# A change to a kernel

A Trainium2 kernel in Tile for eight cores. Each change is traced through the code before it is run; then its result is given, and at the end why.

## The inputs

From the reference program:

~~~python
kernel_name = 'mk_vit_tower_d1_tok_img1024_r4_9f3988'
~~~

The reference program's inputs, by name, type and shape, before any split over the cores:

~~~text
x: bfloat16 [4, 512, 256, 4]
L0_tok_weight: bfloat16 [256, 4]
L0_tok_weighted_sum: bfloat16 [256, 256]
L0_attn_W_qkv: bfloat16 [256, 768]
L0_attn_b_qkv: bfloat16 [768]
L0_attn_W_proj: bfloat16 [256, 256]
L0_attn_b_proj: bfloat16 [256]
L0_ffn_Wr: bfloat16 [256, 8]
L0_ffn_br: bfloat16 [8]
L0_ffn_W1: bfloat16 [8, 256, 1024]
L0_ffn_b1: bfloat16 [8, 1024]
L0_ffn_W2: bfloat16 [8, 1024, 256]
L0_ffn_b2: bfloat16 [8, 256]
~~~

## The kernel

This version passes the check below.

~~~python
import contextlib
import numpy as np
import ml_dtypes
from concourse import mybir
import concourse.bass as bass
from concourse.kernels.custom_comms import mesh
F = mybir.dt.float32
B = mybir.dt.bfloat16
I32 = mybir.dt.int32
AF = mybir.ActivationFunctionType
OP = mybir.AluOpType
AX = mybir.AxisListType
GROUPS = [list(range(8))]
BF = ml_dtypes.bfloat16
def input_shard_spec():
    return {"x": (("core_a", "core_b"), None, None, None)}
def _slopes():
    s = np.array([2.0 ** (-0.5 * (i + 1)) for i in range(16)], np.float32)
    return s.astype(BF).astype(np.float32)
def _constants():
    sl = _slopes()
    iloc = np.arange(256, dtype=np.float32)
    qc = np.zeros((2, 128, 4, 256), np.float32)
    kc = np.zeros((128, 4, 512), np.float32)
    for h in range(16):
        t, r = h // 4, 32 * (h % 4)
        for par in range(2):
            qc[par, r + 16, t, 128:] = sl[h]
            qc[par, r + 17, t, 128:] = -iloc[128:]
            qc[par, r + 18, t, :] = par * sl[h]
            qc[par, r + 19, t, :] = -iloc * par
        kc[r + 16, t, 0:128] = iloc[:128]
        kc[r + 17, t, 0:128] = sl[h]
        kc[r + 18, t, 256:] = iloc - 256
        kc[r + 19, t, 256:] = sl[h]
    p = np.arange(128)
    tri = np.minimum(p[None, :] - p[:, None], 0).astype(np.float32)
    slopes = np.array([2.0 ** (-0.5 * (i + 1)) for i in range(16)])
    decay = np.exp(slopes[None, :, None] * np.minimum(p[:, None, None] - p[None, None, :], 0)).astype(np.float32)
    eye = np.eye(128, dtype=np.float32)
    upper = (p[:, None] < p[None, :]).astype(np.float32)
    iota1 = np.broadcast_to(np.arange(1, 257, dtype=np.float32), (128, 256))
    misc = np.concatenate([eye, tri, upper, iota1], axis=1)
    pmask = np.zeros((8, 128, 8), np.float32)
    for r in range(8):
        pmask[r, :, :r] = 1.0
    onehot = np.zeros((8, 8, 256), np.float32)
    for e in range(8):
        onehot[e, e, :] = 1.0
    return qc, kc, decay, misc, pmask, onehot
def kernel(tc, ins, outs):
    nc = tc.nc
    qc_np, kc_np, se_np, misc_np, pmask_np, oh_np = _constants()
    qc_d = nc.inline_tensor(qc_np.astype(BF), name="c_qc")
    kc_d = nc.inline_tensor(kc_np.astype(BF), name="c_kc")
    se_d = nc.inline_tensor(se_np.astype(BF), name="c_se")
    misc_d = nc.inline_tensor(misc_np.astype(BF), name="c_misc")
    pmask_d = nc.inline_tensor(pmask_np, name="c_pmask")
    oh_d = nc.inline_tensor(oh_np.astype(BF), name="c_oh")
    xin = ins["x"][:, :, :, :].rearrange("b t i d -> (b t) (i d)")
    with (
        tc.tile_pool(name="sb", bufs=1) as sb,
        tc.tile_pool(name="wk", bufs=2) as wk,
        nc.allow_non_contiguous_dma(reason="small bias vectors"),
        contextlib.ExitStack() as phase,
    ):
        pbig = phase.enter_context(tc.tile_pool(name="pbig", bufs=2, space=bass.MemoryType.PSUM))
        psm = phase.enter_context(tc.tile_pool(name="psm", bufs=2, space=bass.MemoryType.PSUM))
        pacc = phase.enter_context(tc.tile_pool(name="pacc", bufs=2, space=bass.MemoryType.PSUM))
        def big(shape, dt=F):
            return pbig.tile(shape, dt, name="big", tag="big")
        def sm(shape, dt=F):
            return psm.tile(shape, dt, name="sm", tag="sm")
        def acc(shape, dt=F):
            return pacc.tile(shape, dt, name="acc", tag="acc")
        ET = mybir.EngineType
        pid = nc.sync.partition_id()
        half = pid % 2
        identt = sb.tile([128, 128], B, name="identt")
        wsb = sb.tile([128, 2, 256], B, name="wsb")
        wsm = sb.tile([128, 2, 4], B, name="wsm")
        xs = [sb.tile([128, 2, 1024], B, name=f"x{hf}") for hf in range(2)]
        wqkv = sb.tile([128, 2, 768], B, name="wqkv")
        qc = sb.tile([128, 4, 256], B, name="qc")
        kc = sb.tile([128, 4, 512], B, name="kc")
        decay = sb.tile([128, 16, 128], B, name="decay")
        misc = sb.tile([128, 640], B, name="misc")
        bv = sb.tile([128, 2], B, name="bv")
        wproj = sb.tile([128, 2, 256], B, name="wproj")
        bproj = sb.tile([1, 256], B, name="bproj")
        bpc = sb.tile([128, 2], B, name="bpc")
        br = sb.tile([128, 8], B, name="br")
        wr = sb.tile([128, 2, 8], B, name="wr")
        pmask = sb.tile([128, 8], F, name="pmask")
        b1p = sb.tile([128, 1024], B, name="b1p")
        b2p = sb.tile([128, 256], B, name="b2p")
        ohp = sb.tile([128, 8, 256], B, name="ohp")
        w1 = [sb.tile([128, 2, 1024], B, name=f"w1_{e}") for e in range(8)]
        w2 = [sb.tile([128, 8, 256], B, name=f"w2_{e}") for e in range(8)]
        bqkv = ins["L0_attn_b_qkv"]
        junk = sb.tile([128, 512], B, name="junk")
        brow = sb.tile([1, 2, 16, 32], B, name="brow")
        quarter = sb.tile([1, 2], B, name="quarter")
        nc.vector.memset(junk[:], 0.0)
        nc.vector.memset(brow[:], 0.0)
        nc.vector.memset(quarter[:, 0:1], 0.25)
        nc.vector.memset(quarter[:, 1:2], 1.0)
        wqk = sb.tile([128, 2, 2, 16, 32], B, name="wqk")
        nc.gpsimd.memset(wqk[:], 0.0)
        with tc.manual_schedule(engines={ET.SP}):
            nc.scalar.dma_start(out=identt[:], in_=misc_d[:, 0:128])
            nc.scalar.dma_start(out=wsb[:], in_=ins["L0_tok_weighted_sum"][:, :].rearrange("(b p) i -> p b i", p=128))
            nc.scalar.dma_start(out=wsm[:], in_=ins["L0_tok_weight"][:, :].rearrange("(b p) d -> p b d", p=128))
            for t in range(2):
                nc.sync.dma_start(out=xs[0][:, t, :], in_=xin[bass.ds(half * 256 + t * 128, 128), :])
            nc.sync.dma_start(out=xs[1][:], in_=xin[bass.ds((1 - half) * 256, 256), :].rearrange("(t p) f -> p t f", p=128))
            nc.scalar.dma_start(out=wqkv[:], in_=ins["L0_attn_W_qkv"][:, :].rearrange("(b p) f -> p b f", p=128))
            nc.sync.dma_start(out=qc[:], in_=qc_d[bass.ds(half, 1), :, :, :].rearrange("o p t q -> p (o t) q"))
            nc.scalar.dma_start(out=brow[:, :, :, 0:16], in_=bqkv[0:512].rearrange("(o w h d) -> o w h d", o=1, w=2, d=16))
            nc.sync.dma_start(out=kc[:], in_=kc_d[:, :, :])
            nc.sync.dma_start(out=bv[:], in_=bqkv[512:768].rearrange("(b p) -> p b", p=128))
            nc.sync.dma_start(out=decay[:], in_=se_d[:, :, :])
            nc.sync.dma_start(out=misc[:, 128:640], in_=misc_d[:, 128:640])
            nc.sync.dma_start(out=wproj[:], in_=ins["L0_attn_W_proj"][:, :].rearrange("(b p) f -> p b f", p=128))
            nc.sync.dma_start(out=bproj[:], in_=ins["L0_attn_b_proj"][:].rearrange("(o c) -> o c", o=1))
            nc.sync.dma_start(out=bpc[:], in_=ins["L0_attn_b_proj"][:].rearrange("(b p) -> p b", p=128))
            nc.sync.dma_start(out=br[:], in_=ins["L0_ffn_br"][:].partition_broadcast(128))
            nc.sync.dma_start(out=wr[:], in_=ins["L0_ffn_Wr"][:, :].rearrange("(b p) e -> p b e", p=128))
            nc.sync.dma_start(out=pmask[:], in_=pmask_d[bass.ds(pid, 1), :, :].rearrange("o p r -> (o p) r"))
            for e in range(8):
                nc.sync.dma_start(out=w1[e][:], in_=ins["L0_ffn_W1"][e, :, :].rearrange("(k p) h -> p k h", p=128))
                nc.sync.dma_start(out=w2[e][:], in_=ins["L0_ffn_W2"][e, :, :].rearrange("(k p) h -> p k h", p=128))
        ident = identt[:]
        upper = misc[:, 256:384]
        iota1 = misc[:, 384:640]
        dg = sb.tile([128, 2, 4, 128], B, name="dg")
        wsmf = sb.tile([128, 2, 4], F, name="wsmf")
        wt_hi = sb.tile([128, 2, 4, 256], B, name="wt_hi")
        wt_lo = sb.tile([128, 2, 4, 256], B, name="wt_lo")
        va = sb.tile([128, 4, 16, 17], B, name="va")
        mhalf = sb.tile([128, 2], F, name="mhalf")
        bqkf = sb.tile([128, 2, 4], F, name="bqkf")
        hnT = sb.tile([128, 2, 512], B, name="hnT")
        hres = sb.tile([128, 2, 256], F, name="hres")
        qa = sb.tile([128, 4, 256], B, name="qa")
        ka = sb.tile([128, 4, 512], B, name="ka")
        wflat = wqk[:].rearrange("p c w h d -> p c w (h d)")
        wbb = sb.tile([128, 2, 128], B, name="wbb")
        oT = sb.tile([128, 2, 768], B, name="oT")
        SW = sb.tile([128, 2, 768], B, name="SW")
        ones = sb.tile([128, 128], B, name="ones")
        avg = sb.tile([128, 128], B, name="avg")
        wrc = sb.tile([128, 2, 8], F, name="wrc")
        wrs = sb.tile([128, 2, 2, 8], B, name="wrs")
        wpT = sb.tile([128, 2, 256], B, name="wpT")
        wpr = sb.tile([128, 2, 8], F, name="wpr")
        wprs = sb.tile([128, 2, 2, 8], B, name="wprs")
        wts_ = sb.tile([128, 2, 2, 4, 8], B, name="wts_")
        wtr = sb.tile([128, 2, 4, 8], F, name="wtr")
        wtrs = sb.tile([128, 2, 2, 4, 8], B, name="wtrs")
        lres = sb.tile([128, 2, 8], F, name="lres")
        def token_weights(ib, ob, ps):
            nc.tensor.matmul(ps, wsb[:, ob, ib * 128:(ib + 1) * 128], dg[:, ob], start=True, stop=True)
            return wt_hi[:, ib, :, ob * 128:(ob + 1) * 128], wt_lo[:, ib, :, ob * 128:(ob + 1) * 128]
        xT = {}
        def turn_x(hf, t, copy):
            xp = (sm if hf == 0 else acc)([128, 8, 128], B)
            for ib in range(2):
                for d in range(4):
                    src = xs[hf][:, t, :].rearrange("p (b i d) -> p b i d", b=2, d=4)[:, ib, :, d]
                    nc.tensor.transpose(xp[:, ib * 4 + d, :], src, ident)
            xT[hf, t] = sb.tile([128, 8, 128], B, name=f"xT{hf}{t}")
            copy(xT[hf, t][:], xp[:])
        hps, hns = {}, {}
        stat = {}
        def tokens(hf, t, pool):
            hp = pool([128, 256])
            hps[hf, t] = hp
            for c in range(8):
                nc.tensor.matmul(hp[:], xT[hf, t][:, c, :], wt_hi[:, c // 4, c % 4, :], start=(c == 0), stop=(c == 7), skip_group_check=True)
        def moments(hf, t):
            hp = hps[hf, t]
            st = wk.tile([128, 6], F, name="st")
            mv = wk.tile([128, 2], F, name="mv")
            rstd = wk.tile([128, 1], F, name="rstd")
            nc.vector.bn_stats(st[:], hp[:])
            nc.vector.bn_aggr(mv[:], st[:])
            nc.vector.tensor_scalar(rstd[:], mv[:, 1:2], 1e-5, None, op0=OP.add)
            nc.gpsimd.tensor_tensor(rstd[:], rstd[:], mhalf[:, 0:1], op=OP.pow)
            stat[hf, t] = mv, rstd
        def normal(hf, t):
            hp, (mv, rstd) = hps[hf, t], stat[hf, t]
            hn = wk.tile([128, 256], B, name="hn")
            nc.vector.tensor_scalar(hn[:], hp[:], mv[:, 0:1], rstd[:], op0=OP.subtract, op1=OP.mult)
            hns[hf, t] = hn
        def turn_h(hf, t):
            tp = (big if hf == 0 else sm)([128, 2, 128], B)
            for cb in range(2):
                nc.tensor.transpose(tp[:, cb, :], hns[hf, t][:, cb * 128:(cb + 1) * 128], ident)
            c0 = hf * 256 + t * 128
            nc.vector.tensor_copy(hnT[:, :, c0:c0 + 128], tp[:])
        def queries(t, pool=sm):
            ps = pool([128, 256])
            for cb in range(2):
                nc.tensor.matmul(ps[:], wflat[:, cb, 0, t * 128:(t + 1) * 128], hnT[:, cb, 0:256], start=(cb == 0), stop=(cb == 1))
            nc.vector.scalar_tensor_tensor(qa[:, t, :], ps[:], bqkf[:, 0, t:t + 1], qc[:, t, :], op0=OP.add, op1=OP.add)
        def keys(hf, t, pool=sm):
            ps = pool([128, 256])
            cs = slice(hf * 256, hf * 256 + 256)
            for cb in range(2):
                nc.tensor.matmul(ps[:], wflat[:, cb, 1, t * 128:(t + 1) * 128], hnT[:, cb, cs], start=(cb == 0), stop=(cb == 1))
            nc.vector.scalar_tensor_tensor(ka[:, t, cs], ps[:], bqkf[:, 1, t:t + 1], kc[:, t, cs], op0=OP.add, op1=OP.add)
        def values(hf):
            ps = sm([128, 2, 256])
            for t in range(2):
                for cb in range(2):
                    c0 = hf * 256 + t * 128
                    nc.tensor.matmul(ps[:, t, :], hnT[:, cb, c0:c0 + 128], wqkv[:, cb, 512:768], start=(cb == 0), stop=(cb == 1))
            nc.scalar.copy(va[:, hf * 2:hf * 2 + 2, :, 0:16], ps[:].rearrange("p t (h d) -> p t h d", d=16))
        pv = []
        pts = {}
        def router_weights():
            ps = sm([128, 8])
            for cb in range(2):
                nc.tensor.matmul(ps[:], avg[:], wr[:, cb, :], start=(cb == 0), stop=(cb == 1))
            for cb in range(2):
                nc.vector.tensor_tensor(wrc[:, cb, :], wr[:, cb, :], ps[:], op=OP.subtract)
            nc.vector.tensor_copy(wrs[:, :, 0, :], wrc[:])
            nc.vector.tensor_tensor(wrs[:, :, 1, :], wrc[:], wrs[:, :, 0, :], op=OP.subtract)
            tp = sm([128, 2, 256], B)
            for a in range(2):
                for b in range(2):
                    nc.tensor.transpose(tp[:, b, a * 128:(a + 1) * 128], wproj[:, a, b * 128:(b + 1) * 128], ident)
            nc.vector.tensor_copy(wpT[:], tp[:])
        def router_fold():
            ps = sm([128, 2, 8])
            for a in range(2):
                for b in range(2):
                    for i in range(2):
                        nc.tensor.matmul(ps[:, a, :], wpT[:, b, a * 128:(a + 1) * 128], wrs[:, b, i, :], start=(b == 0 and i == 0), stop=(b == 1 and i == 1))
            nc.vector.tensor_copy(wpr[:], ps[:])
            nc.vector.tensor_copy(wprs[:, :, 0, :], wpr[:])
            nc.vector.tensor_tensor(wprs[:, :, 1, :], wpr[:], wprs[:, :, 0, :], op=OP.subtract)
        def residual(t):
            hp = hps[0, t]
            for c in range(8):
                nc.tensor.matmul(hp[:], xT[0, t][:, c, :], wt_lo[:, c // 4, c % 4, :], start=False, stop=False, skip_group_check=True)
            for cb in range(2):
                nc.tensor.matmul(hp[:], bv[:, cb:cb + 1].to_broadcast([128, 128]), wproj[:, cb, :], start=False, stop=False, skip_group_check=True)
            nc.tensor.matmul(hp[:], ones[0:1, :], bproj[:], start=False, stop=True, skip_group_check=True)
            nc.scalar.copy(hres[:, t, :], hp[:])
        def residual_fold():
            wt = wk.tile([128, 2, 4, 8], F, name="wt")
            nc.vector.tensor_tensor(wt[:], wsm[:].unsqueeze(3).to_broadcast([128, 2, 4, 8]), wrc[:].unsqueeze(2).to_broadcast([128, 2, 4, 8]), op=OP.mult)
            nc.vector.tensor_copy(wts_[:, :, 0], wt[:])
            nc.vector.tensor_tensor(wts_[:, :, 1], wt[:], wts_[:, :, 0], op=OP.subtract)
            ps = sm([128, 2, 4, 8])
            for ib in range(2):
                for ob in range(2):
                    for i in range(2):
                        nc.tensor.matmul(ps[:, ib], wsb[:, ob, ib * 128:(ib + 1) * 128], wts_[:, ob, i], start=(ob == 0 and i == 0), stop=(ob == 1 and i == 1))
            nc.vector.tensor_copy(wtr[:], ps[:])
            nc.vector.tensor_copy(wtrs[:, 0], wtr[:])
            nc.vector.tensor_tensor(wtrs[:, 1], wtr[:], wtrs[:, 0], op=OP.subtract)
        def residual_logits():
            ps = sm([128, 2, 8])
            for q in range(2):
                for c in range(8):
                    for i in range(2):
                        nc.tensor.matmul(ps[:, q, :], xT[0, q][:, c, :], wtrs[:, i, c // 4, c % 4, :], start=(c == 0 and i == 0), stop=False)
                for i in range(2):
                    for cb in range(2):
                        nc.tensor.matmul(ps[:, q, :], bv[:, cb:cb + 1].to_broadcast([128, 128]), wprs[:, cb, i, :], start=False, stop=False)
                        nc.tensor.matmul(ps[:, q, :], bpc[:, cb:cb + 1].to_broadcast([128, 128]), wrs[:, cb, i, :], start=False, stop=(i == 1 and cb == 1))
            nc.vector.tensor_copy(lres[:], ps[:])
        def scores(hf, pair):
            t, g = pair // 2, (pair % 2) * 2
            pt = sb.tile([128, 2, 2, 256], B, name=f"pt{hf}{pair}", tag="pt", bufs=6)
            ps = big([128, 2, 2, 256])
            for k in range(2):
                for a in range(2):
                    r = 32 * (g + a)
                    nc.tensor.matmul(ps[:, a, k, :], ka[r:r + 32, t, (hf * 2 + k) * 128:(hf * 2 + k + 1) * 128], qa[r:r + 32, t, :], start=True, stop=True, tile_position=(r, 0))
            nc.scalar.activation(pt[:], ps[:], AF.Exp)
            pts[hf, pair] = pt
        def fade(pair):
                pt = pts[0, pair]
                dgl = pt[:].rearrange("p a k (s q) -> p a (k s) q", q=128)[:, :, 0::3, :]
                nc.gpsimd.tensor_tensor(dgl, dgl, decay[:, pair * 2:pair * 2 + 2, :].unsqueeze(2).to_broadcast([128, 2, 2, 128]), op=OP.mult)
        def weighted(hf, pair):
            pt = pts[hf, pair]
            for a in range(2):
                h = pair * 2 + a
                for q in range(2):
                    for k in range(2):
                        if len(pv) < 2:
                            pv.append(acc([128, 16, 17]))
                        nc.tensor.matmul(pv[q][:, h, :], pt[:, a, k, q * 128:(q + 1) * 128], va[:, hf * 2 + k, h, :], start=(hf == 0 and h == 0 and k == 0), stop=(hf == 1 and k == 1), skip_group_check=True)
        with tc.manual_schedule(engines={ET.PE, ET.DVE, ET.Activation, ET.Pool}):
            wu = big([128, 512])
            for i in range(9):
                nc.tensor.matmul(wu[:], junk[:, 0:128], junk[:], start=True, stop=True)
            nc.gpsimd.memset(mhalf[:], -0.5)
            nc.vector.tensor_copy(wsmf[:], wsm[:])
            for ob in range(2):
                for d in range(4):
                    if ob == 1 and d >= 2:
                        nc.gpsimd.tensor_scalar(dg[:, ob, d, :], ident, wsmf[:, ob, d:d + 1], 0.0, op0=OP.mult, op1=OP.add)
                    else:
                        nc.vector.tensor_scalar(dg[:, ob, d, :], ident, wsmf[:, ob, d:d + 1], None, op0=OP.mult)
            lows = []
            for ob in range(2):
                for ib in range(2):
                    ps = (big, acc)[ob]([128, 512])
                    hi, lo = token_weights(ib, ob, ps[:])
                    if ib == 0:
                        nc.scalar.copy(hi, ps[:])
                    else:
                        nc.vector.tensor_copy(hi, ps[:])
                    lows.append((lo, ps, hi))
            turn_x(0, 0, nc.vector.tensor_copy)
            turn_x(0, 1, nc.scalar.copy)
            for lo, ps, hi in lows[2:]:
                nc.vector.tensor_tensor(lo, ps[:], hi, op=OP.subtract)
            nc.gpsimd.memset(va[:, :, :, 16:17], 1.0)
            for cb in range(2):
                nc.gpsimd.tensor_scalar(wqk[:, cb, 0, :, 0:16], wqkv[:, cb, 0:256].rearrange("p (h d) -> p h d", d=16), 0.25, 0.0, op0=OP.mult, op1=OP.add)
                nc.gpsimd.tensor_copy(wqk[:, cb, 1, :, 0:16], wqkv[:, cb, 256:512].rearrange("p (h d) -> p h d", d=16))
            nc.gpsimd.memset(ones[:], 1.0)
            tokens(0, 0, sm)
            moments(0, 0)
            bp = acc([128, 2, 4])
            for w_ in range(2):
                for t in range(4):
                    nc.tensor.matmul(bp[:, w_, t:t + 1], brow[:, w_, t * 4:(t + 1) * 4, :], quarter[:, w_:w_ + 1], start=True, stop=True)
            nc.scalar.copy(bqkf[:], bp[:])
            tokens(0, 1, sm)
            turn_x(1, 0, nc.scalar.copy)
            turn_x(1, 1, nc.scalar.copy)
            moments(0, 1)
            normal(0, 0)
            nc.vector.tensor_tensor(lows[0][0], lows[0][1][:], lows[0][2], op=OP.subtract)
            normal(0, 1)
            nc.vector.tensor_tensor(lows[1][0], lows[1][1][:], lows[1][2], op=OP.subtract)
            nc.gpsimd.memset(avg[:], 1.0 / 256.0)
            nc.gpsimd.memset(wbb[:], 0.0)
            nc.gpsimd.memset(oT[:], 0.0)
            nc.gpsimd.memset(SW[:], 0.0)
            nc.gpsimd.memset(b1p[:], 0.0)
            nc.gpsimd.memset(b2p[:], 0.0)
            nc.gpsimd.memset(ohp[:], 0.0)
            nc.sync.dma_start(out=b1p[0:8, :], in_=ins["L0_ffn_b1"][:, :])
            nc.sync.dma_start(out=b2p[0:8, :], in_=ins["L0_ffn_b2"][:, :])
            nc.sync.dma_start(out=ohp[0:8, :, :], in_=oh_d[:, :, :])
            turn_h(0, 0)
            tokens(1, 0, acc)
            turn_h(0, 1)
            queries(0, big)
            keys(0, 0, big)
            scores(0, 0)
            moments(1, 0)
            scores(0, 1)
            residual(0)
            residual(1)
            queries(1)
            keys(0, 1)
            tokens(1, 1, acc)
            values(0)
            normal(1, 0)
            moments(1, 1)
            queries(2)
            keys(0, 2)
            scores(0, 2)
            normal(1, 1)
            fade(0)
            turn_h(1, 0)
            scores(0, 3)
            fade(1)
            queries(3)
            keys(0, 3)
            turn_h(1, 1)
            weighted(0, 0)
            scores(0, 4)
            fade(2)
            keys(1, 0)
            weighted(0, 1)
            scores(0, 5)
            fade(3)
            values(1)
            weighted(0, 2)
            scores(0, 6)
            fade(4)
            keys(1, 1)
            weighted(0, 3)
            scores(0, 7)
            fade(5)
            keys(1, 2)
            weighted(0, 4)
            scores(1, 0)
            fade(6)
            keys(1, 3)
            weighted(0, 5)
            scores(1, 1)
            fade(7)
            weighted(0, 6)
            scores(1, 2)
            weighted(1, 0)
            router_weights()
            scores(1, 3)
            weighted(0, 7)
            weighted(1, 1)
            scores(1, 4)
            weighted(1, 2)
            router_fold()
            scores(1, 5)
            weighted(1, 3)
            residual_fold()
            scores(1, 6)
            weighted(1, 4)
            residual_logits()
            scores(1, 7)
            weighted(1, 5)
            weighted(1, 6)
            weighted(1, 7)
        h2 = sb.tile([128, 2, 256], F, name="h2")
        xnb = sb.tile([128, 2, 256], B, name="xnb")
        st2 = sb.tile([128, 2, 6], F, name="st2")
        mv2 = sb.tile([128, 2, 2], F, name="mv2")
        rstd2 = sb.tile([128, 2], F, name="rstd2")
        lg = sb.tile([128, 2, 8], F, name="lg")
        lgc = sb.tile([128, 2, 8], F, name="lgc")
        rs = sb.tile([128, 2, 16], F, name="rs")
        y = sb.tile([128, 2, 256], B, name="y")
        yT = [sb.tile([128, 2, 128], B, name=f"yT{q}") for q in range(2)]
        nmean = sb.tile([128, 2], F, name="nmean")
        nbias = sb.tile([128, 2], F, name="nbias")
        okm = sb.tile([128, 32], F, name="okm")
        okc = sb.tile([128, 1], F, name="okc")
        okb = sb.tile([128, 1], B, name="okb")
        bad = sb.tile([1, 4], I32, name="bad")
        pp = [None, None]
        def project(check):
            for q in range(2):
                nc.vector.reciprocal(rs[:, q, :], pv[q][:, :, 16])
                nc.vector.tensor_tensor(y[:, q, :].rearrange("p (h d) -> p h d", d=16), pv[q][:, :, 0:16], rs[:, q, :].unsqueeze(2).to_broadcast([128, 16, 16]), op=OP.mult)
            if check:
                nc.vector.tensor_scalar(okm[:], rs[:].rearrange("p q h -> p (q h)"), 1e-15, None, op0=OP.is_ge)
                nc.vector.scalar_tensor_tensor(okm[:], rs[:].rearrange("p q h -> p (q h)"), 1e15, okm[:], op0=OP.is_le, op1=OP.mult, accum_out=okc[:])
                nc.vector.tensor_copy(okb[:], okc[:])
            for q in range(2):
                tp = big([128, 2, 128], B)
                for cb in range(2):
                    nc.tensor.transpose(tp[:, cb, :], y[:, q, cb * 128:(cb + 1) * 128], ident)
                if q == 0:
                    nc.scalar.copy(yT[q][:], tp[:])
                else:
                    nc.vector.tensor_copy(yT[q][:], tp[:])
            if check:
                nc.tensor.matmul(okp, ones[:], okb[:], start=True, stop=True)
                nc.vector.tensor_scalar(bad[:, 0:1], lp[0:1, 2, 0:1], 4095.5, None, op0=OP.is_lt)
            for q in range(2):
                for cb in range(2):
                    nc.tensor.matmul(pp[q], yT[q][:, cb, :], wproj[:, cb, :], start=(cb == 0), stop=(cb == 1))
            for q in range(2):
                for cb in range(2):
                    for i in range(2):
                        nc.tensor.matmul(lp[:, q, :], yT[q][:, cb, :], wprs[:, cb, i, :], start=(cb == 0 and i == 0), stop=(cb == 1 and i == 1))
            for q in range(2):
                nc.vector.tensor_tensor(h2[:, q, :], pp[q], hres[:, q, :], op=OP.add)
                nc.vector.bn_stats(st2[:, q, :], h2[:, q, :])
            for q in range(2):
                nc.vector.bn_aggr(mv2[:, q, :], st2[:, q, :])
            nc.vector.tensor_scalar(rstd2[:], mv2[:, :, 1], 1e-5, None, op0=OP.add)
            nc.vector.tensor_tensor(lgc[:], lp[:, 0:2, :], lres[:], op=OP.add)
            nc.vector.tensor_scalar(nmean[:], mv2[:, :, 0], -1.0, None, op0=OP.mult)
            nc.gpsimd.tensor_tensor(rstd2[:], rstd2[:], mhalf[:, 0:2], op=OP.pow)
        def spin(n, pool=big):
            wu = pool([128, 512])
            for i in range(n):
                nc.tensor.matmul(wu[:, 0:128], junk[:, 0:128], junk[:, 0:128], start=True, stop=True)
        def exact_attention():
            tri = sb.tile([128, 4, 128], F, name="tri", tag="ptf", bufs=1)
            for hh in range(4):
                nc.vector.tensor_scalar(tri[:, hh, :], misc[:, 128:256], 2.0 ** (-0.5 * (hh + 1)), None, op0=OP.mult)
            qt = sb.tile([128, 256], B, name="qt", tag="pt", bufs=6)
            kt = sb.tile([128, 512], B, name="kt", tag="pt", bufs=6)
            with tc.For_i(0, 4, 1) as t:
                nc.vector.tensor_copy(qt[:], qa[:, bass.ds(t, 1), :].rearrange("p o q -> p (o q)"))
                nc.vector.tensor_copy(kt[:], ka[:, bass.ds(t, 1), :].rearrange("p o k -> p (o k)"))
                for hh in range(4):
                    r = 32 * hh
                    for q in range(2):
                        ps = big([128, 512])
                        nc.tensor.matmul(ps[:], qt[r:r + 32, q * 128:(q + 1) * 128], kt[r:r + 32, :], start=True, stop=True, tile_position=(r, 0))
                        dia = ps[:, q * 128:(q + 1) * 128]
                        nc.vector.tensor_tensor(dia, dia, tri[:, hh, :], op=OP.add)
                        mx = wk.tile([128, 1], F, name="mx")
                        nc.vector.reduce_max(mx[:], ps[:], axis=AX.X)
                        nc.vector.tensor_scalar(mx[:], mx[:], -1.0, None, op0=OP.mult)
                        pe = sb.tile([128, 512], B, name="pe", tag="pt", bufs=6)
                        nc.scalar.activation(pe[:], ps[:], AF.Exp, bias=mx[:])
                        tp = big([128, 4, 128], B)
                        for k in range(4):
                            nc.tensor.transpose(tp[:, k, :], pe[:, k * 128:(k + 1) * 128], ident)
                        pq = sb.tile([128, 4, 128], B, name="pq", tag="pt", bufs=6)
                        nc.vector.tensor_copy(pq[:], tp[:])
                        for k in range(4):
                            nc.tensor.matmul(pv[q][:, bass.ds(t * 4 + hh, 1), :], pq[:, k, :], va[:, k, bass.ds(t * 4 + hh, 1), :], start=(k == 0), stop=(k == 3))
                nc.vector.tensor_scalar(tri[:], tri[:], 0.25, None, op0=OP.mult)
        with tc.manual_schedule(engines={ET.PE, ET.DVE, ET.Activation, ET.Pool}):
            lp = acc0 = sm([128, 3, 8])
            ps = sm([128, 2, 256])
            pp = [ps[:, 0, :], ps[:, 1, :]]
            okp = lp[:, 2, 0:1]
            project(True)
            spin(8)
        flag = nc.values_load(bad[0:1, 0:1], min_val=0, max_val=1, skip_runtime_bounds_check_because="a comparison gives 0 or 1")
        with tc.If(flag > 0):
            exact_attention()
            project(False)
        top = sb.tile([128, 2, 8], F, name="top")
        ntop = sb.tile([128, 2], F, name="ntop")
        ex = sb.tile([128, 2, 8], F, name="ex")
        sel = sb.tile([128, 2, 8], B, name="sel")
        wts = sb.tile([128, 2, 8], F, name="wts")
        wsum = sb.tile([128, 2], F, name="wsum")
        rank1 = sb.tile([128, 2, 8], F, name="rank1")
        cnt = sb.tile([128, 8], F, name="cnt")
        cnti = sb.tile([1, 8], I32, name="cnti")
        offi = sb.tile([1, 8], I32, name="offi")
        scan = sb.tile([1, 8], F, name="scan")
        zero8 = sb.tile([1, 8], F, name="zero8")
        nc.gpsimd.memset(zero8[:], 0.0)
        warm = sb.tile([1, 1], F, name="warm")
        with tc.manual_schedule(engines={ET.PE, ET.DVE, ET.Activation}):
            nc.vector.tensor_tensor(nbias[:], nmean[:], rstd2[:], op=OP.mult)
            nc.scalar.activation(xnb[:, 0, :], h2[:, 0, :], AF.Identity, bias=nbias[:, 0:1], scale=rstd2[:, 0:1])
            for q in range(2):
                nc.vector.scalar_tensor_tensor(lg[:, q, :], lgc[:, q, :], rstd2[:, q:q + 1], br[:], op0=OP.mult, op1=OP.add)
            for q in range(2):
                nc.vector.max(top[:, q, :], lg[:, q, :])
            for q in range(2):
                nc.vector.tensor_scalar(sel[:, q, :], lg[:, q, :], top[:, q, 1:2], None, op0=OP.is_ge)
            spin(16)
            rk = sm([128, 3, 8])
            nc.tensor.matmul(rk[:, 2, :], ones[:], sel[:, 0, :], start=True, stop=False)
            nc.tensor.matmul(rk[:, 2, :], ones[:], sel[:, 1, :], start=False, stop=True)
            nc.tensor.matmul(rk[:, 0, :], upper, sel[:, 0, :], start=True, stop=True)
            nc.tensor.matmul(rk[:, 1, :], ones[:], sel[:, 0, :], start=True, stop=False)
            nc.tensor.matmul(rk[:, 1, :], upper, sel[:, 1, :], start=False, stop=True)
            spin(8)
            nc.vector.tensor_scalar(ntop[:], top[:, :, 0], -1.0, None, op0=OP.mult)
            nc.vector.tensor_scalar(xnb[:, 1, :], h2[:, 1, :], mv2[:, 1, 0:1], rstd2[:, 1:2], op0=OP.subtract, op1=OP.mult)
            for q in range(2):
                nc.scalar.activation(ex[:, q, :], lg[:, q, :], AF.Exp, bias=ntop[:, q:q + 1])
            nc.scalar.activation(warm[:], ex[0:1, 1, 0:1], AF.Gelu)
            nc.vector.tensor_scalar(cnti[:], rk[0:1, 2, :], 1.0, None, op0=OP.max)
            nc.vector.tensor_copy(cnt[:], rk[:, 2, :])
            nc.vector.scalar_tensor_tensor(rank1[:], rk[:, 0:2, :], 1.0, sel[:], op0=OP.add, op1=OP.mult)
        cnt_all = sb.tile([128, 8, 8], F, name="cnt_all")
        mesh.tile_mesh_allgather_device(tc, cnt_all[:], cnt[:], "R p f -> S p R f", replica_groups=GROUPS)
        phase.close()
        pm = phase.enter_context(tc.tile_pool(name="pm", bufs=1, space=bass.MemoryType.PSUM, reuse_waits="tile"))
        pn = [nc.tensor.shape_register(e) for e in range(8)]
        an = [nc.scalar.shape_register(e) for e in range(8)]
        dn = [nc.vector.shape_register(e) for e in range(8)]
        vals = {}
        def load_counts(et):
            _, vals[et] = nc.values_load_multi_w_load_instructions(cnti[0:1, :], engines=[et], min_val=1, max_val=256, skip_runtime_bounds_check_because="counts of 256 tokens, raised to at least 1")
        def set_shapes(eng, regs, et, e0, step):
            v = vals[et][e0 % 8:e0 % 8 + 4]
            eng.move_shape(regs[e0:e0 + 4], [[(1, n), (step, 2)] if step else [(1, n)] for n in v])
        def offsets():
            yield nc.vector.tensor_tensor_scan(scan[:], cnt[0:1, :], zero8[:], 0.0, op0=OP.add, op1=OP.add)
            yield nc.vector.tensor_tensor(scan[:], scan[:], cnt[0:1, :], op=OP.subtract)
            yield nc.vector.tensor_scalar(offi[:], scan[:], 512.0, None, op0=OP.min)
        offs = {}
        def load_offsets(et):
            _, offs[et] = nc.values_load_multi_w_load_instructions(offi[0:1, :], engines=[et], min_val=0, max_val=512, skip_runtime_bounds_check_because="lowered to at most 512")
        wb = sb.tile([128, 2, 128], F, name="wb")
        S = sb.tile([128, 8, 2, 256], B, name="S")
        ST = sb.tile([128, 8, 128], B, name="ST")
        osb = sb.tile([128, 4, 256], B, name="osb")
        ots = [sb.tile([128, 2, 256], B, name=f"ots{i}") for i in range(2)]
        for i in range(2):
            nc.gpsimd.memset(ots[i][:], 0.0)
        xgs = [sb.tile([128, 2, 256], B, name=f"xgs{i}") for i in range(2)]
        gT = [sb.tile([128, 8, 256], B, name=f"gT{i}") for i in range(2)]
        def select(e):
            for t in range(2):
                nc.vector.tensor_scalar(S[:, e, t, :], iota1, rank1[:, t, e:e + 1], None, op0=OP.is_equal)
        def weigh(e, eng, et):
            for t in range(2):
                if eng is nc.gpsimd:
                    eng.tensor_scalar(SW[:, t, bass.ds(offs[et][e], 256)], S[:, e, t, :], wb[:, t, e:e + 1], 0.0, op0=OP.mult, op1=OP.add)
                else:
                    eng.tensor_scalar(SW[:, t, bass.ds(offs[et][e], 256)], S[:, e, t, :], wb[:, t, e:e + 1], None, op0=OP.mult)
        tmp = sb.tile([128, 8, 8], F, name="tmp")
        base = sb.tile([128, 8], F, name="base")
        gr = sb.tile([128, 2, 8], F, name="gr")
        def gates():
            for q in range(2):
                yield nc.vector.scalar_tensor_tensor(wts[:, q, :], ex[:, q, :], 1.0, sel[:, q, :], op0=OP.mult, op1=OP.mult, accum_out=wsum[:, q:q + 1])
            yield nc.vector.reciprocal(wsum[:], wsum[:])
            yield nc.vector.tensor_tensor(wts[:], wts[:], wsum[:].unsqueeze(2).to_broadcast([128, 2, 8]), op=OP.mult)
        def keep():
            yield nc.vector.tensor_tensor(tmp[:], cnt_all[:].rearrange("p r e -> p e r"), pmask[:].unsqueeze(1).to_broadcast([128, 8, 8]), op=OP.mult)
            yield nc.vector.reduce_sum(base[:], tmp[:], axis=AX.X)
            yield nc.vector.tensor_tensor(gr[:], rank1[:], base[:].unsqueeze(1).to_broadcast([128, 2, 8]), op=OP.add)
            yield nc.vector.scalar_tensor_tensor(wb[:, :, 0:8], gr[:], 512.0, wts[:], op0=OP.is_le, op1=OP.mult)
        fin = pm.tile([128, 2, 256], F, name="fin")
        state = {}
        def gather(e):
            xg = pm.tile([128, 2, 256], F, name="xg", tag="xg", bufs=1)
            for cb in range(2):
                for t in range(2):
                    nc.tensor.matmul(xg[:, cb, :].shape_from_register(pn[e]), xnb[:, t, cb * 128:(cb + 1) * 128], S[:, e, t, :].shape_from_register(pn[e]), start=(t == 0), stop=(t == 1))
            nc.vector.tensor_copy(xgs[e % 2][:].shape_from_register(dn[e]), xg[:].shape_from_register(dn[e]))
        def first(e):
            for u in range(4):
                hp = pm.tile([128, 2, 256], F, name="hp", tag="hp", bufs=4)
                for k in range(2):
                    hb = u * 2 + k
                    o = hp[:, k, :].shape_from_register(pn[e])
                    nc.tensor.matmul(o, b1p[:, hb * 128:(hb + 1) * 128], ohp[:, e, :].shape_from_register(pn[e]), start=True, stop=False)
                    for cb in range(2):
                        nc.tensor.matmul(o, w1[e][:, cb, hb * 128:(hb + 1) * 128], xgs[e % 2][:, cb, :].shape_from_register(pn[e]), start=False, stop=(cb == 1))
                nc.scalar.activation(gT[e % 2][:, u * 2:(u + 1) * 2, :].shape_from_register(an[e]), hp[:].shape_from_register(an[e]), AF.Gelu)
        def second(e):
            op_ = pm.tile([128, 2, 256], F, name="op", tag="op", bufs=2)
            for cb in range(2):
                for hb in range(8):
                    nc.tensor.matmul(op_[:, cb, :].shape_from_register(pn[e]), w2[e][:, hb, cb * 128:(cb + 1) * 128], gT[e % 2][:, hb, :].shape_from_register(pn[e]), start=(hb == 0), stop=(hb == 7))
            nc.vector.tensor_copy(ots[e % 2][:].shape_from_register(dn[e]), op_[:].shape_from_register(dn[e]))
        def place(e):
            nc.vector.tensor_copy(oT[:, :, bass.ds(offs[ET.DVE][e], 256)], ots[e % 2][:])
        wTp = sb.tile([128, 2, 128], B, name="wTp")
        with tc.manual_schedule(engines={ET.PE, ET.DVE, ET.Activation, ET.Pool}):
            load_counts(ET.PE)
            set_shapes(nc.tensor, pn, ET.PE, 0, 0)
            load_counts(ET.Activation)
            set_shapes(nc.scalar, an, ET.Activation, 0, 256)
            set_shapes(nc.scalar, an, ET.Activation, 4, 256)
            off_, gate_, keep_ = offsets(), gates(), keep()
            select(0)
            load_counts(ET.DVE)
            set_shapes(nc.vector, dn, ET.DVE, 0, 256)
            next(off_)
            select(1)
            gather(0)
            next(off_)
            first(0)
            set_shapes(nc.tensor, pn, ET.PE, 4, 0)
            next(gate_)
            next(off_)
            gather(1)
            next(gate_)
            set_shapes(nc.vector, dn, ET.DVE, 4, 256)
            load_offsets(ET.DVE)
            load_offsets(ET.Pool)
            select(2)
            next(gate_)
            gather(2)
            select(3)
            next(gate_)
            for i in range(1, 9):
                if i < 8:
                    first(i)
                if i < 6:
                    gather(i + 2)
                if i == 1:
                    next(keep_)
                if 1 <= i < 5:
                    select(i + 3)
                if i == 1:
                    next(keep_)
                second(i - 1)
                if i == 1:
                    next(keep_)
                place(i - 1)
                if i == 1:
                    next(keep_)
                    nc.gpsimd.tensor_copy(wbb[:, :, 0:8], wb[:, :, 0:8])
                    for e in range(4):
                        weigh(e, nc.gpsimd, ET.Pool)
                if i == 5:
                    weigh(4, nc.vector, ET.DVE)
                if i == 6:
                    weigh(5, nc.vector, ET.DVE)
                    weigh(6, nc.vector, ET.DVE)
                if i == 7:
                    weigh(7, nc.vector, ET.DVE)
                if i == 6:
                    tp = pm.tile([128, 2, 128], B, name="xg", tag="xg", bufs=1)
                    for t in range(2):
                        nc.tensor.transpose(tp[:, t, :], wbb[:, t, :], ident)
                    nc.scalar.copy(wTp[:], tp[:])
                if i == 7:
                    for t in range(2):
                        nc.tensor.matmul(fin[:, t, :], wTp[:, t, :], b2p[:], start=(t == 0), stop=False, skip_group_check=True)
            for h in range(2):
                sp = pm.tile([128, 4, 128], B, name="xg", tag="xg", bufs=1)
                for j in range(4):
                    b = h * 2 + j // 2
                    nc.tensor.transpose(sp[:, j, :], SW[:, j % 2, b * 128:(b + 1) * 128], ident)
                nc.scalar.copy(ST[:, h * 4:(h + 1) * 4, :], sp[:])
            for b in range(4):
                tr = pm.tile([128, 256], F, name="hp", tag="hp", bufs=4)
                for cb in range(2):
                    nc.tensor.matmul(tr[:, cb * 128:(cb + 1) * 128], oT[:, cb, b * 128:(b + 1) * 128], ident, start=True, stop=True)
                if b % 2:
                    nc.scalar.copy(osb[:, b, :], tr[:])
                else:
                    nc.vector.tensor_copy(osb[:, b, :], tr[:])
            for b in range(4):
                for t in range(2):
                    nc.tensor.matmul(fin[:, t, :], ST[:, b * 2 + t, :], osb[:, b, :], start=False, stop=(b == 3), skip_group_check=True)
        res = sb.tile([128, 2, 256], B, name="res")
        nc.vector.tensor_tensor(res[:], fin[:], h2[:], op=OP.add)
        every = sb.tile([128, 8, 512], B, name="every")
        mesh.tile_mesh_allgather_device(tc, every[:], res[:].rearrange("p t c -> p (t c)"), "R p f -> S p R f", replica_groups=GROUPS)
        nc.sync.dma_start(
            out=outs[0][:, :, :].rearrange("b t c -> (b t) c").rearrange("(r t p) c -> p (r t) c", t=2, p=128),
            in_=every[:].rearrange("p r (t c) -> p (r t) c", t=2),
        )
~~~

## The check

Each version is built for the chip and then run in the instruction-level simulator with its race detector on. The run must end, and the outputs must be finite and agree with the reference within bounds. A version can fail by a data race, a semaphore race, a deadlock, NaN or inf, wrong values, a read of memory that it has not written, or a refusal by the build. The simulator fills memory that was never written with NaN and refuses most reads of bytes that still belong to an earlier tile. Tile gives a tile its slot at its first write; tiles of one tag take their slots in the order in which the code first writes them, while other ready work may be reordered; a deadlock over slots is found when the kernel is built. The race detector takes semaphore waits and drains, with what follows from them, as order. Queue order serves between TensorE's matmuls and transposes, except in the row-tile case below; on another engine it does not order a compute instruction's write after an earlier compute instruction's read, whatever the distance. It also counts as data races, when nothing orders them, two engines on one PSUM bank and 32-partition quadrant, reads included; two matmuls from different row tiles of one tiling mode into one bank and quadrant; and two Pool instructions in which different Q7 cores both read or both write the same 16 partitions, the cores being counted from each operand's start partition. A wait on an engine's compute instruction covers its earlier compute instructions. Most reads of SBUF or PSUM bytes last written under another tensor's name are refused, padding included.

## Change 1, to the kernel above

~~~diff
--- before.py
+++ after.py
@@ -262,17 +262,16 @@
             nc.vector.tensor_copy(wtr[:], ps[:])
             nc.vector.tensor_copy(wtrs[:, 0], wtr[:])
             nc.vector.tensor_tensor(wtrs[:, 1], wtr[:], wtrs[:, 0], op=OP.subtract)
-        def residual_logits():
-            ps = sm([128, 2, 8])
-            for q in range(2):
-                for c in range(8):
-                    for i in range(2):
-                        nc.tensor.matmul(ps[:, q, :], xT[0, q][:, c, :], wtrs[:, i, c // 4, c % 4, :], start=(c == 0 and i == 0), stop=False)
+        def residual_logits(q):
+            ps = sm([128, 8])
+            for c in range(8):
                 for i in range(2):
-                    for cb in range(2):
-                        nc.tensor.matmul(ps[:, q, :], bv[:, cb:cb + 1].to_broadcast([128, 128]), wprs[:, cb, i, :], start=False, stop=False)
-                        nc.tensor.matmul(ps[:, q, :], bpc[:, cb:cb + 1].to_broadcast([128, 128]), wrs[:, cb, i, :], start=False, stop=(i == 1 and cb == 1))
-            nc.vector.tensor_copy(lres[:], ps[:])
+                    nc.tensor.matmul(ps[:], xT[0, q][:, c, :], wtrs[:, i, c // 4, c % 4, :], start=(c == 0 and i == 0), stop=False)
+            for i in range(2):
+                for cb in range(2):
+                    nc.tensor.matmul(ps[:], bv[:, cb:cb + 1].to_broadcast([128, 128]), wprs[:, cb, i, :], start=False, stop=False)
+                    nc.tensor.matmul(ps[:], bpc[:, cb:cb + 1].to_broadcast([128, 128]), wrs[:, cb, i, :], start=False, stop=(i == 1 and cb == 1))
+            nc.vector.tensor_copy(lres[:, q, :], ps[:])
         def scores(hf, pair):
             t, g = pair // 2, (pair % 2) * 2
             pt = sb.tile([128, 2, 2, 256], B, name=f"pt{hf}{pair}", tag="pt", bufs=6)
@@ -396,6 +395,7 @@
             fade(5)
             keys(1, 2)
             weighted(0, 4)
+            router_weights()
             scores(1, 0)
             fade(6)
             keys(1, 3)
@@ -403,21 +403,21 @@
             scores(1, 1)
             fade(7)
             weighted(0, 6)
+            router_fold()
             scores(1, 2)
             weighted(1, 0)
-            router_weights()
+            residual_fold()
             scores(1, 3)
             weighted(0, 7)
             weighted(1, 1)
             scores(1, 4)
             weighted(1, 2)
-            router_fold()
+            residual_logits(0)
             scores(1, 5)
             weighted(1, 3)
-            residual_fold()
+            residual_logits(1)
             scores(1, 6)
             weighted(1, 4)
-            residual_logits()
             scores(1, 7)
             weighted(1, 5)
             weighted(1, 6)
@@ -541,14 +541,14 @@
                 nc.vector.max(top[:, q, :], lg[:, q, :])
             for q in range(2):
                 nc.vector.tensor_scalar(sel[:, q, :], lg[:, q, :], top[:, q, 1:2], None, op0=OP.is_ge)
-            spin(16)
+            spin(10)
             rk = sm([128, 3, 8])
             nc.tensor.matmul(rk[:, 2, :], ones[:], sel[:, 0, :], start=True, stop=False)
             nc.tensor.matmul(rk[:, 2, :], ones[:], sel[:, 1, :], start=False, stop=True)
             nc.tensor.matmul(rk[:, 0, :], upper, sel[:, 0, :], start=True, stop=True)
             nc.tensor.matmul(rk[:, 1, :], ones[:], sel[:, 0, :], start=True, stop=False)
             nc.tensor.matmul(rk[:, 1, :], upper, sel[:, 1, :], start=False, stop=True)
-            spin(8)
+            spin(6)
             nc.vector.tensor_scalar(ntop[:], top[:, :, 0], -1.0, None, op0=OP.mult)
             nc.vector.tensor_scalar(xnb[:, 1, :], h2[:, 1, :], mv2[:, 1, 0:1], rstd2[:, 1:2], op0=OP.subtract, op1=OP.mult)
             for q in range(2):
@@ -645,24 +645,25 @@
             select(0)
             load_counts(ET.DVE)
             set_shapes(nc.vector, dn, ET.DVE, 0, 256)
+            gather(0)
+            select(1)
+            set_shapes(nc.tensor, pn, ET.PE, 4, 0)
             next(off_)
-            select(1)
-            gather(0)
-            next(off_)
+            next(gate_)
             first(0)
-            set_shapes(nc.tensor, pn, ET.PE, 4, 0)
-            next(gate_)
+            select(2)
             next(off_)
             gather(1)
             next(gate_)
+            next(off_)
+            next(gate_)
+            select(3)
+            gather(2)
+            next(gate_)
+            load_offsets(ET.Pool)
             set_shapes(nc.vector, dn, ET.DVE, 4, 256)
             load_offsets(ET.DVE)
-            load_offsets(ET.Pool)
-            select(2)
-            next(gate_)
-            gather(2)
-            select(3)
-            next(gate_)
+            next(keep_)
             for i in range(1, 9):
                 if i < 8:
                     first(i)
@@ -674,22 +675,19 @@
                     select(i + 3)
                 if i == 1:
                     next(keep_)
-                second(i - 1)
-                if i == 1:
-                    next(keep_)
-                place(i - 1)
+                if i == 8:
+                    sp = pm.tile([128, 8, 128], B, name="xg", tag="xg", bufs=1)
+                    for j in range(8):
+                        nc.tensor.transpose(sp[:, j, :], SW[:, j % 2, (j // 2) * 128:(j // 2 + 1) * 128], ident)
+                    nc.vector.tensor_copy(ST[:], sp[:])
                 if i == 1:
                     next(keep_)
                     nc.gpsimd.tensor_copy(wbb[:, :, 0:8], wb[:, :, 0:8])
-                    for e in range(4):
+                if 1 <= i < 5:
+                    for e in range(0 if i == 1 else i + 3, i + 4):
                         weigh(e, nc.gpsimd, ET.Pool)
-                if i == 5:
-                    weigh(4, nc.vector, ET.DVE)
-                if i == 6:
-                    weigh(5, nc.vector, ET.DVE)
-                    weigh(6, nc.vector, ET.DVE)
-                if i == 7:
-                    weigh(7, nc.vector, ET.DVE)
+                second(i - 1)
+                place(i - 1)
                 if i == 6:
                     tp = pm.tile([128, 2, 128], B, name="xg", tag="xg", bufs=1)
                     for t in range(2):
@@ -699,24 +697,16 @@
                     for t in range(2):
                         nc.tensor.matmul(fin[:, t, :], wTp[:, t, :], b2p[:], start=(t == 0), stop=False, skip_group_check=True)
             for h in range(2):
-                sp = pm.tile([128, 4, 128], B, name="xg", tag="xg", bufs=1)
+                tr = pm.tile([128, 2, 256], B, name="hp", tag="hp", bufs=4)
                 for j in range(4):
                     b = h * 2 + j // 2
-                    nc.tensor.transpose(sp[:, j, :], SW[:, j % 2, b * 128:(b + 1) * 128], ident)
-                nc.scalar.copy(ST[:, h * 4:(h + 1) * 4, :], sp[:])
-            for b in range(4):
-                tr = pm.tile([128, 256], F, name="hp", tag="hp", bufs=4)
-                for cb in range(2):
-                    nc.tensor.matmul(tr[:, cb * 128:(cb + 1) * 128], oT[:, cb, b * 128:(b + 1) * 128], ident, start=True, stop=True)
-                if b % 2:
-                    nc.scalar.copy(osb[:, b, :], tr[:])
-                else:
-                    nc.vector.tensor_copy(osb[:, b, :], tr[:])
-            for b in range(4):
-                for t in range(2):
+                    nc.tensor.transpose(tr[:, j // 2, (j % 2) * 128:(j % 2 + 1) * 128], oT[:, j % 2, b * 128:(b + 1) * 128], ident)
+                (nc.vector.tensor_copy, nc.scalar.copy)[h](osb[:, h * 2:h * 2 + 2, :], tr[:])
+            res = sb.tile([128, 2, 256], B, name="res")
+            for t in range(2):
+                for b in range(4):
                     nc.tensor.matmul(fin[:, t, :], ST[:, b * 2 + t, :], osb[:, b, :], start=False, stop=(b == 3), skip_group_check=True)
-        res = sb.tile([128, 2, 256], B, name="res")
-        nc.vector.tensor_tensor(res[:], fin[:], h2[:], op=OP.add)
+                nc.vector.tensor_tensor(res[:, t, :], fin[:, t, :], h2[:, t, :], op=OP.add)
         every = sb.tile([128, 8, 512], B, name="every")
         mesh.tile_mesh_allgather_device(tc, every[:], res[:].rearrange("p t c -> p (t c)"), "R p f -> S p R f", replica_groups=GROUPS)
         nc.sync.dma_start(
~~~

### Trace

1. The diff, hunk by hunk.
 - `residual_logits(q)`: one call per q, `ps = sm([128, 8])`, writes `lres[:, q, :]`.
 - Attention schedule: `router_weights`, `router_fold`, `residual_fold` move earlier; the logits become two calls.
 - `spin(16)` to 10 and `spin(8)` to 6: junk matmuls in `big`.
 - Expert prologue: order of `gather`, `select`, `off_`, `gate_`, `keep_`, `set_shapes`, `load_offsets`.
 - Loop: all `weigh` calls go to Pool; the `SW` transposes move to i == 8 in one `xg` tile, with a DVE copy to `ST`.
 - Tail: `oT` goes through real transposes into bf16 `hp` tiles; the `fin` loop has t outside; `res` is added per t.

2. Router chain. Does every consumer follow its producer? `router_weights` writes `wrc`, `wrs`, `wpT` before scores(1,0). `router_fold` (after weighted(0,6)) reads `wpT`, `wrs` and writes `wprs`. `residual_fold` (after weighted(1,0)) reads `wsm`, `wrc` and writes `wtrs`. Calls (0) and (1) of the logits read `wtrs`, `wprs`, `wrs`, `bv`, `bpc`. `lres` is read whole in `project`, and both halves are written by then. The inputs `avg`, `wr`, `wproj` are written well before.

3. Slots of `sm` (2). The early `hps[0, t]` tiles end at `residual`, before these moves. After that each `sm` tile is written by PE and read soon after by a DVE or ACT instruction emitted in the same helper. keys(1,2), `router_weights` (ps, tp), keys(1,3): a new tile waits for a copy that comes earlier in its engine's order, so no cycle forms. The `pt` order of scores against weighted is unchanged.

4. Logit accumulation. Per call the first matmul has start at c = 0, i = 0 and the last has stop at i = 1, cb = 1: 16 + 8 matmuls into one bank with one start. The two q values now use separate tiles. Values are the same as before.

5. Generator counts. `off_` has three yields: it is advanced after the second PE `set_shapes`, after `select(2)`, and after the second gate. That gives scan, subtract, `offi`; `load_offsets(ET.Pool)` and then `load_offsets(ET.DVE)` come after the third. `gate_` has four yields and four calls before the loop, so `wts` is complete. `keep_` has four: one before the loop, and at i = 1 the unchanged one after `gather`, the one after `select`, and the one before the `wbb` copy. The fourth writes `wb[:, :, 0:8]`, just ahead of the first `weigh`. No StopIteration, no missing step.

6. Shape registers. `gather(0)` needs `pn[0]`, `dn[0]`, both set. `gather(1)`, `gather(2)` and, at i = 1, `gather(3)` use indices 1 to 3. `gather(4)` at i = 2 uses `dn[4]`, set before the loop; `pn[4]` is set before `first(0)`.

7. Could the prologue lock up on `xg` (bufs=1) or `xgs`? DVE order: copy of gather 0, select 1, scan, gate 1, select 2, subtract, copy of gather 1, gate 2, `offi`, gate 3, select 3, copy of gather 2. PE order: gather 0, first 0, gather 1, gather 2. Gather 2's matmuls wait for the copy of gather 1; that copy waits only for PE's gather 1. Copy 2 into `xgs[0]` waits for first 0, already earlier on PE. The early `next(keep_)` waits on `cnt_all`, whose all-gather is emitted before and needs only `cnt`. No cycle.

8. `weigh` on Pool. Range at i = 1 is 0..4, with `select(4)` emitted just above; i = 2 gives 5 after `select(5)`; i = 4 gives 7 after `select(7)`. Each e occurs once, ascending, which matters because each call writes 256 columns and the next overwrites from its own offset. The two-op form with `0.0` is chosen by `eng is nc.gpsimd`; operands are in SBUF, so legal. Every access starts at partition 0, so the same Q7 core owns the same partitions each time. Offsets reach at most 512 + 256 = 768, the width of `SW`, which was zeroed. The DVE-to-Pool edges (`S`, `wb`) come from Tile.

9. `sp` at i == 8: [128, 8, 128] bf16 is 2048 bytes, one bank. Tile order under `xg`: gather 7 at i = 5, `tp` at i = 6, `sp` at i = 8. Index j gives block j // 2 and t = j % 2, hence `ST[:, b * 2 + t]`, the same as the old h * 4 + j. All eight weighs are emitted by i = 4. All 1024 columns are written before the copy.

10. `tr`: [128, 2, 256] bf16, 1 KiB, under `hp`. h = 1, j = 3: b = 3, cb = 1, target `tr[:, 1, 128:256]`, lands in `osb[:, 3, 128:256]`. The four transposes cover all 512 elements, even runs on 4-byte starts, which the Trainium skill's PSUM page says land at their own addresses. Such a transpose clears its bank's bits, but `fin` lives in a different bank. bf16 in, bf16 out: exact, like the former product with identity.

11. `fin` is one bank: 2 × 256 × 4 = 2048 bytes. With t outside, DVE reads `fin[:, 0, :]` while PE next writes `fin[:, 1, :]`. Is that a bank conflict? The Trainium skill's PSUM page makes disjoint columns of one bank and quadrant a collision, so an order is needed. Tile tracks dependencies by bank within a tensor and serializes a same-bank pair of different engines; these accesses are to one tile, with no critical section. So the t = 1 matmuls wait for the DVE add. `project` has the same shape: `okp` written, `lp[0:1, 2, 0:1]` read by DVE, then `lp[:, q, :]` written by PE.

12. Accumulation in `fin`: the bias matmul at t = 0 starts and clears the bank; t = 1 finds clear bits and overwrites. The later four per t have start=False, so all add. `res` halves are both written before the all-gather; each add has one PSUM input.

13. Space: PSUM in `pm` is 1 + 1 + 4 + 2 = 8 banks, as before. SBUF gains no tile. The shorter spins write scratch nobody reads.

14. Forecast: every order, index and slot checked closes. The riskiest new access is `nc.vector.tensor_tensor(res[:, t, :], fin[:, t, :], ...)` at t = 0 beside matmuls into the same bank, closed by the same-tile bank dependency. A pass is expected.

Verdict before the run: it passes the check (chance of passing: 86 in 100).

### Result

The version passed the check.

## Why change 1 passed

A near version read memory that it had not written, or went out of bounds:

~~~text
concourse.bass_interp.WorkerFailure: Worker process crashed during simulation: 1 (exit code 1), 2 (exit code 1), 3 (exit code 1), 4 (exit code 1), 5 (exit code 1), 7 (exit code 1)
Worker 1 raised RuntimeError: Attempt to read data for sbuf tensor S_1201 (id: 167) accessed memory that's uninitialized
(The other workers' errors are in this exception's `raised`, and on stderr.)
~~~

From that version to this one:

~~~diff
--- before.py
+++ after.py
@@ -684,5 +684,6 @@
                     next(keep_)
                     nc.gpsimd.tensor_copy(wbb[:, :, 0:8], wb[:, :, 0:8])
-                    for e in range(8):
+                if 1 <= i < 5:
+                    for e in range(0 if i == 1 else i + 3, i + 4):
                         weigh(e, nc.gpsimd, ET.Pool)
                 second(i - 1)
~~~

The fragile place is the order of `select(e)`, the only writer of `S[:, e, t, :]`, and `weigh(e, ...)`, which reads it. `select` for 0 to 3 runs before the loop; the line `select(i + 3)` under `if 1 <= i < 5` then fills 4, 5, 6, 7 at i = 1, 2, 3, 4. The line `for e in range(0 if i == 1 else i + 3, i + 4)` reads 0 to 4 at i = 1 and then 5, 6, 7 at i = 2, 3, 4, each time after that trip's `select`.

The near version had `for e in range(8)` inside the i == 1 block, so `weigh(5, ...)` read `S[:, 5, t, :]` one trip before its writer. Tile cannot tie a read to a writer not yet emitted. The message, `Attempt to read data for sbuf tensor S_1201` with `uninitialized`, names `S`; that slice 5 is met first is likely, as the message gives no index. The rule, from the check's text and the message: bytes must be written before an instruction such as this `tensor_scalar` reads them. Before the change, Pool's `range(4)` took only slices filled before the loop, and DVE took 4 to 7 at i = 5 to 7.

On a chip. No chip run of this version is shown, and a pass in the simulator leaves that open.

The trace in hindsight. The forecast was right. Step 8 decides it: it pairs "Range at i = 1 is 0..4, with `select(4)` emitted just above" with 5 after `select(5)` and 7 after `select(7)`, the very order the near version broke. Step 14 ranked the `fin` add beside the t = 1 matmuls as riskiest; the pass settles, for the simulator only, that this pair is ordered, and also that the prologue's order on the single `xg` slot builds without a cycle.

To carry over. When consumers are pulled earlier in a software-pipelined loop, list for each trip which slices the producer has filled and which the moved loop's range reads, and check that no index runs ahead of its writer.
